# A change to a kernel

A Trainium2 kernel in raw Bass. Each change is traced through the code before it is run; then its result is given, and at the end why.

## The inputs

From the reference program:

~~~python
kernel_name = 'mk_recurrent_d2_jaxref_r8_695a0a'
~~~

The reference program's inputs, by name, type and shape:

~~~text
L0_attn_x: float32 [8, 512, 128]
L0_attn_Wq: float32 [128, 128]
L0_attn_Wk: float32 [128, 128]
L0_attn_Wv: float32 [128, 128]
L0_attn_Wo: float32 [128, 128]
L0_attn_bo: float32 [128]
L0_attn_gamma: float32 [128]
L0_attn_beta: float32 [128]
L0_ffn_router_w: float32 [8, 128]
L0_ffn_w1: float32 [8, 512, 128]
L0_ffn_b1: float32 [8, 512]
L0_ffn_w2: float32 [8, 128, 512]
L0_ffn_b2: float32 [8, 128]
L1_attn_Wqkv: float32 [384, 128]
L1_attn_bqkv: float32 [384]
L1_attn_Wd: float32 [128, 128]
L1_attn_bd: float32 [128]
L1_ffn_w_g: float32 [128, 8]
L1_ffn_c_fc: float32 [8, 128, 512]
L1_ffn_c_proj: float32 [8, 512, 128]
~~~

## The kernel

This version passes the check below. Parts that the changes do not touch are left out, as marked.

~~~python
from contextlib import ExitStack
from itertools import count
import concourse.bass as bass
import numpy as np
from concourse import mybir
P = 128
B, L, D = 8, 512, 128
T = B * L
NT = T // P
LT = L // P
E, H = 8, 512
HC = H // P
NH = 16
HD = D // NH
# ... lines 15 to 17 left out
OWN = 8
PRODS = 4
RING = 32
# ... lines 21 to 37 left out
class Chain:
    def __init__(self, eng, sem):
        self.eng, self.sem, self.n = eng, sem, 0
    def __call__(self, ins):
        self.n += 1
        ins.then_inc(self.sem, 1)
        self.eng.wait_ge(self.sem, self.n)
def tensors(nc, ctx):
    sems, stage = [], next(STAGES)
    def sb(name, shape, dt=F32):
        return ctx.enter_context(nc.sbuf_tensor(name, shape, dt))
    def sem(name):
        sems.append(nc.alloc_semaphore(f"{name}_{stage}"))
        return sems[-1]
# ... lines 52 to 57 left out
def normalise(nc, name, x_dram, x, xn, xnT, wg, ident, bank, loads=None):
    G = LT
    with ExitStack() as ctx:
        sb, sem = tensors(nc, ctx)
# ... lines 62 to 78 left out
        def _(dve):
            link = Chain(dve, dve_done)
            def statistics(g):
                s = slice(g * G, (g + 1) * G)
# ... lines 83 to 90 left out
                nc.vector.tensor_scalar(rstd[:, s], mv[:, s, 1], EPS, None, ALU.add).then_inc(var_ready, 1)
            def scale(g):
                dve.wait_ge(std_ready, g + 1)
                s = slice(g * G, (g + 1) * G)
                link(nc.vector.reciprocal(rstd[:, s], rstd[:, s]))
                for t in range(g * G, (g + 1) * G):
                    last = nc.vector.tensor_scalar(xn[:, t, :], x[:, t, :], mv[:, t, 0:1], rstd[:, t:t + 1],
                                                   ALU.subtract, ALU.mult)
# ... lines 99 to 105 left out
        def _(pe):
            def gate_logits(g):
                pe.wait_ge(copied, g + 1)
                for t in range(g * G, (g + 1) * G):
                    nc.tensor.matmul(bank[7][:, t * E:(t + 1) * E], xnT[:, t * P:(t + 1) * P], wg[:, :], start=True, stop=True)
# ... lines 111 to 121 left out
        def _(act):
# ... lines 123 to 126 left out
            for g in range(B):
# ... lines 128 to 130 left out
                nc.scalar.copy(xnT[:, g * L:(g + 1) * L], bank[g % 2][:, :]).then_inc(copied, 1)
def linear_attention(nc, xn, xnT, s, rows, mv, rstd, wk, wqv, wo, w_in, ident, bank):
    with ExitStack() as ctx:
        sb, sem = tensors(nc, ctx)
# ... lines 135 to 150 left out
        def _(pe):
            def project(b):
                if b >= 1:
                    pe.wait_ge(k_exp, b)
                nc.tensor.matmul(ps_k[:, :], wk[:, :], xnT[:, b * L:(b + 1) * L], start=True, stop=True).then_inc(k_mm, 1)
# ... lines 156 to 158 left out
                for t in range(LT):
                    last = nc.tensor.matmul(ps_qv[t // 2][:, (t % 2) * 256:(t % 2 + 1) * 256],
                                            xnT[:, b * L + t * P:b * L + (t + 1) * P],
                                            wqv[:, :, :].rearrange("p a d -> p (a d)"), start=True, stop=True)
                last.then_inc(qv_mm, 1)
            pe.wait_ge(w_in, 16 * 7)
# ... lines 165 to 206 left out
        def _(act):
            for b in range(B):
# ... lines 209 to 213 left out
                nc.scalar.activation(ek[:, :], ps_k[:, :], ACT.Exp, bias=neg_kmax[:, 0:1],
# ... lines 215 to 219 left out
                for i in range(2):
                    last = nc.scalar.copy(v[:, 2 * i:2 * i + 2, :],
# ... lines 222 to 227 left out
                for t in range(LT):
                    last = nc.scalar.activation(eq[:, t, :], ps_qv[t // 2][:, (t % 2) * 256:(t % 2) * 256 + P], ACT.Exp,
                                                bias=neg_qmax[:, t:t + 1], accum_out=qsum[:, b % 2, t:t + 1])
# ... lines 231 to 234 left out
                nc.scalar.copy(eqT[:, :], ps_qT[:, :]).then_inc(q_copied, 1)
# ... lines 236 to 238 left out
        def _(dve):
            link = Chain(dve, dve_done)
            def row(i):
                return rows[:, i:i + 1, :].broadcast_to([P, LT, D])
# ... lines 243 to 251 left out
            dve.wait_ge(w_in, 16 * 7)
# ... lines 253 to 262 left out
            for b in range(B):
# ... lines 264 to 274 left out
                nc.vector.tensor_scalar(cw[:, :], ps_c[:, P:2 * P], rk[:, 0:1], float(D) ** -0.5, ALU.mult,
# ... lines 276 to 280 left out
                for t in range(LT):
                    last = nc.vector.scalar_tensor_tensor(out=y[:, t, :], in0=ps_o[:, t * P:(t + 1) * P],
                                                          scalar=rq[:, t:t + 1], in1=xn[:, b * LT + t, :],
                                                          op0=ALU.mult, op1=ALU.add)
                last.then_inc(out_read, 1)
                dve.wait_ge(out_read, b + 1)
                link(nc.vector.tensor_tensor(y, y, row(0), ALU.add))
# ... lines 288 to 293 left out
            nc.vector.tensor_scalar(rstd[:, :], mv[:, :, 1], EPS, None, ALU.add).then_inc(var_ready, 1)
            dve.wait_ge(std_ready, 1)
            link(nc.vector.reciprocal(rstd[:, :], rstd[:, :]))
def finish_layernorm(nc, pool, done, part, b, s, rows, mv, rstd):
    if part == 0:
        if b:
            pool.wait_ge(done, b)
        for t in range(b * LT, (b + 1) * LT):
            last = nc.gpsimd.tensor_scalar(s[:, t, :], s[:, t, :], mv[:, t, 0:1], rstd[:, t:t + 1], ALU.subtract, ALU.mult)
        last.then_inc(done, 1)
    else:
        y = s[:, b * LT:(b + 1) * LT, :]
        for n, op in ((0, ALU.mult), (1, ALU.add)):
            pool.wait_ge(done, B + 2 * b + n)
            nc.gpsimd.tensor_tensor(y, y, rows[:, n + 1:n + 2, :].broadcast_to([P, LT, D]), op).then_inc(done, 1)
def gate(nc, name, capacity, cw, cwT_dram, const, bank, loads=None):
    with ExitStack() as ctx:
        sb, sem = tensors(nc, ctx)
        logit = sb(name + "logit", [P, NT, E])
# ... lines 313 to 315 left out
        oh = sb(name + "oh", [P, 2, E, NT])
        wt = sb(name + "wt", [P, 2, NT])
        gap = sb(name + "gap", [P, NT])
        cw2 = sb(name + "cw2", [P, E, NT])
        cwT = sb(name + "cwT", [P, 2, P])
        totals = sb(name + "totals", [P, 2, E, NT])
        before = sb(name + "before", [P, 2, E, NT])
        oh_ready = sem(name + "oh_ready")
        gap_ready, gap_exp, dve_done = sem(name + "gap_ready"), sem(name + "gap_exp"), sem(name + "dve_done")
        ranks_mm, cw_ready, cw_turned = sem(name + "ranks_mm"), sem(name + "cw_ready"), sem(name + "cw_turned")
        cw_copied, cw_out = sem(name + "cw_copied"), sem(name + "cw_out")
        block = ctx.enter_context(nc.Block())
        iota8, ones, upper, ident = const["iota8"], const["ones"], const["upper"], const["ident"]
        @block.sync
        def _(sp):
            if loads:
                loads(sp)
            if cwT_dram is not None:
                sp.wait_ge(cw_copied, 1)
                for h in range(2):
                    sp.dma_start(cwT_dram.rearrange("(h e) (t p) -> h (e t) p", h=2, p=P)[h],
                                 cwT[:, h, :]).then_inc(cw_out, 16)
                sp.wait_ge(cw_out, 32)
        @block.tensor
        def _(pe):
            if capacity:
                pe.wait_ge(oh_ready, 1)
                ohf = oh[:, :, :, :].rearrange("p k e t -> p (k e t)")
                nc.tensor.matmul(bank[1][:, :], upper[:, :], ohf, start=True, stop=True)
                nc.tensor.matmul(bank[2][:, :], ones[:, :], ohf, start=True, stop=True).then_inc(ranks_mm, 1)
            if cwT_dram is not None:
                pe.wait_ge(cw_ready, 1)
                for h in range(2):
                    last = nc.tensor.transpose(bank[3][:, h * P:(h + 1) * P],
                                               cw[:, h * 4:(h + 1) * 4, :].rearrange("p e t -> p (e t)"), ident[:, :])
                last.then_inc(cw_turned, 1)
        @block.scalar
        def _(act):
            act.wait_ge(gap_ready, 1)
            nc.scalar.activation(gap[:, :], gap[:, :], ACT.Exp).then_inc(gap_exp, 1)
        @block.vector
        def _(dve):
            link = Chain(dve, dve_done)
            link(nc.vector.tensor_copy(logit[:, :, :].rearrange("p t e -> p (t e)"), bank[7][:, 0:NT * E]))
            for t in range(NT):
                last = nc.vector.max(top[:, t, :], logit[:, t, :])
            link(last)
            for t in range(NT):
                last = nc.vector.max_index(idx[:, t, :], top[:, t, :], logit[:, t, :])
            link(last)
            nc.vector.tensor_tensor(gap[:, :], top[:, :, 1], top[:, :, 0], ALU.subtract).then_inc(gap_ready, 1)
            link(nc.vector.tensor_copy(idxf[:, :, :], idx[:, :, 0:2].rearrange("p t k -> p k t")))
            for k in range(2):
                last = nc.vector.tensor_tensor(oh[:, k, :, :], iota8[:, :].rearrange("p (e a) -> p e a", a=1).broadcast_to([P, E, NT]),
                                               idxf[:, k:k + 1, :].broadcast_to([P, E, NT]), ALU.is_equal)
            last.then_inc(oh_ready, 1)
            dve.wait_ge(oh_ready, 1)
            dve.wait_ge(gap_exp, 1)
            link(nc.vector.tensor_scalar(wt[:, 1, :], gap[:, :], 1.0, None, ALU.add))
            link(nc.vector.reciprocal(wt[:, 0, :], wt[:, 1, :]))
            link(nc.vector.tensor_tensor(wt[:, 1, :], gap[:, :], wt[:, 0, :], ALU.mult))
            if capacity:
                flat = "p k e t -> p (k e t)"
                dve.wait_ge(ranks_mm, 1)
                link(nc.vector.tensor_copy(totals[:, :, :, :].rearrange(flat), bank[2][:, :]))
                for k in range(2):
                    for e in range(E):
                        last = nc.vector.tensor_tensor_scan(before[:, k, e, :], ones[:, 0:NT], totals[:, k, e, :],
                                                            0.0 if k == 0 else before[:, 0, e, NT - 1:NT],
                                                            ALU.mult, ALU.add)
                    link(last)
                link(nc.vector.tensor_tensor(before[:, :, :, :], before[:, :, :, :], totals[:, :, :, :], ALU.subtract))
                link(nc.vector.tensor_tensor(before[:, :, :, :].rearrange(flat), before[:, :, :, :].rearrange(flat), bank[1][:, :], ALU.add))
                link(nc.vector.scalar_tensor_tensor(out=oh[:, :, :, :].rearrange(flat), in0=before[:, :, :, :].rearrange(flat),
                                                    scalar=float(capacity), in1=oh[:, :, :, :].rearrange(flat),
                                                    op0=ALU.is_lt, op1=ALU.mult))
            link(nc.vector.tensor_tensor(cw2[:, :, :], oh[:, 0, :, :], wt[:, 0:1, :].broadcast_to([P, E, NT]), ALU.mult))
            link(nc.vector.tensor_tensor(cw[:, :, :], oh[:, 1, :, :], wt[:, 1:2, :].broadcast_to([P, E, NT]), ALU.mult))
            nc.vector.tensor_tensor(cw[:, :, :], cw[:, :, :], cw2[:, :, :], ALU.add).then_inc(cw_ready, 1)
            if cwT_dram is not None:
                dve.wait_ge(cw_turned, 1)
# ... lines 397 to 590 stand in the diff
        self.nc, self.xnT, self.acc, self.cw, self.h = nc, xnT, acc, cw, hidden
        self.w1_dram, self.w2_dram = w1_dram, w2_dram
        self.up_banks, self.down_bank = up_banks, down_bank
        self.w1 = [sb(f"step_w1_{i}", [P, H]) for i in range(2)]
        self.w2 = [sb(f"step_w2_{i}", [P, HC, D]) for i in range(2)]
        self.term = sb("step_term", [P, 2, LT, D])
        self.w_in = [sem(f"step_w_in{i}") for i in range(2)]
        self.up_mm, self.gelu_done, self.down_mm = sem("step_up_mm"), sem("step_gelu"), sem("step_down_mm")
        self.term_done, self.acc_done = sem("step_term"), sem("step_acc")
    def load_expert(self, sp, e):
        if e >= 2:
            sp.wait_ge(self.down_mm, (e - 1) * self.NC)
        sp.dma_start(self.w1[e % 2][:, :], self.w1_dram[e]).then_inc(self.w_in[e % 2], 16)
        sp.dma_start(self.w2[e % 2][:, :, :], self.w2_dram[e].rearrange("(c p) d -> p c d", p=P)).then_inc(self.w_in[e % 2], 16)
    def up(self, pe, k):
        e, c = divmod(k, self.NC)
        pe.wait_ge(self.w_in[e % 2], 32 * (e // 2 + 1))
        for hc in range(HC):
            if k >= 1:
                pe.wait_ge(self.gelu_done, (k - 1) * HC + hc + 1)
            self.nc.tensor.matmul(self.up_banks[hc][:, :], self.w1[e % 2][:, hc * P:(hc + 1) * P],
                                  self.xnT[:, c * L:(c + 1) * L], start=True, stop=True).then_inc(self.up_mm, 1)
    def down(self, pe, k):
        e = k // self.NC
        pe.wait_ge(self.gelu_done, (k + 1) * HC)
        if k >= 1:
            pe.wait_ge(self.term_done, k)
        for j in range(LT):
            for hc in range(HC):
                last = self.nc.tensor.matmul(self.down_bank[:, j * P:(j + 1) * P], self.h[k % 2][:, hc, j * P:(j + 1) * P],
                                             self.w2[e % 2][:, hc, :], start=(hc == 0), stop=(hc == HC - 1))
        last.then_inc(self.down_mm, 1)
    def gelu(self, act, k):
        if k >= 2:
            act.wait_ge(self.down_mm, k - 1)
        for hc in range(HC):
            act.wait_ge(self.up_mm, k * HC + hc + 1)
            self.nc.scalar.activation(self.h[k % 2][:, hc, :], self.up_banks[hc][:, :], ACT.Gelu).then_inc(self.gelu_done, 1)
    def weigh(self, act, k):
        e, c = divmod(k, self.NC)
        if k >= self.NC + 2:
            act.wait_ge(self.acc_done, k - self.NC - 1)
        act.wait_ge(self.down_mm, k + 1)
        for j in range(LT):
            t = c * LT + j
            out = self.acc[:, t, :] if e == 0 else self.term[:, k % 2, j, :]
            last = self.nc.scalar.activation(out, self.down_bank[:, j * P:(j + 1) * P], ACT.Copy, scale=self.cw[:, e, t:t + 1])
        last.then_inc(self.term_done, 1)
    def add(self, pool, k):
        if k < self.NC:
            return
        c = k % self.NC
        pool.wait_ge(self.term_done, k + 1)
        if k > self.NC:
            pool.wait_ge(self.acc_done, k - self.NC)
        out = self.acc[:, c * LT:(c + 1) * LT, :]
        self.nc.gpsimd.tensor_tensor(out, out, self.term[:, k % 2, :, :], ALU.add).then_inc(self.acc_done, 1)
def combine(nc, name, x, s, acc, out, out_dram, stored, wait, ident, bank):
    with ExitStack() as ctx:
        sb, sem = tensors(nc, ctx)
        g = sb(name + "g", [P, 2, LT, P])
        turned, silu_done, prod_done, done = sem(name + "turned"), sem(name + "silu"), sem(name + "prod"), sem(name + "done")
        block = ctx.enter_context(nc.Block())
        @block.tensor
        def _(pe):
            for b in range(B if ident is not None else 0):
                if b >= 2:
                    pe.wait_ge(silu_done, b - 1)
                for t in range(LT):
                    last = nc.tensor.transpose(bank[b % 2][:, t * P:(t + 1) * P],
                                               acc[:, (b * LT + t) * P:(b * LT + t + 1) * P], ident[:, :])
                last.then_inc(turned, 1)
        @block.scalar
        def _(act):
            for b in range(B):
                if ident is not None:
                    act.wait_ge(turned, b + 1)
                    terms = bank[b % 2][:, :].rearrange("p (t d) -> p t d", t=LT)
                else:
                    terms = acc[:, b * LT:(b + 1) * LT, :]
# ... lines 671 to 674 left out
        def _(dve):
            for b in range(B):
                ts = slice(b * LT, (b + 1) * LT)
# ... lines 678 to 680 left out
                nc.vector.tensor_tensor(out[:, ts, :], g[:, b % 2, :, :], x[:, ts, :], ALU.add).then_inc(done, 1)
# ... lines 682 to 689 left out
def project_qkv(nc, xnT, wT, wsT, bias, rot, w_in, bank, k_stack, q_stack, vT_dram):
    with ExitStack() as ctx:
        sb, sem = tensors(nc, ctx)
        part = sb("rot_part", [P, 2, L])
# ... lines 694 to 709 left out
        def _(sp):
            sp.wait_ge(ones_set, 1)
            for b in range(B):
                sp.dma_start(k_stack[b, :, ROWS:].rearrange("h r s t -> r h (s t)"),
                             pad[:, :].rearrange("p (a q) -> p a q", a=1).broadcast_to([PAD, 2, NSLOT * L])).then_inc(pad_out, 16)
            for n in range(B // 2):
                sp.wait_ge(v_done, 2 * n + 2)
                sp.dma_start(vT_dram[:, 2 * n * L:(2 * n + 2) * L], v[:, n % 2, :, :].rearrange("p b t -> p (b t)")).then_inc(v_out[n % 2], 16)
                for b0, b1 in GROUPS:
                    if b1 not in (2 * n + 1, 2 * n + 2):
                        continue
                    for i, (stack, parts) in enumerate(((q_stack, Q_PARTS), (k_stack, K_PARTS))):
                        sp.wait_ge(split_done, 2 * (b1 - 1) + i + 1)
                        for term, p in enumerate(parts):
                            for hh in range(2):
                                sp.dma_start(stack[b0:b1, hh, term * HD:(term + 1) * HD].rearrange("b d s t -> (d s) b t"),
                                             split[64 * hh:64 * hh + 64, i, b0:b1, p, :]).then_inc(stacked, 16)
# ... lines 727 to 731 left out
        def _(pe):
            pe.wait_ge(w_in, 64)
            for b in range(B):
                rhs = xnT[:, b * L:(b + 1) * L]
                for n, i in enumerate((0, 3, 1, 4, 2)):
# ... lines 737 to 740 left out
                    lhsT = wT[:, i * D:(i + 1) * D] if i < 3 else wsT[:, (i - 3) * D:(i - 2) * D]
                    nc.tensor.matmul(bank[i][:, :], lhsT, rhs, start=True, stop=True).then_inc(mm, 1)
        @block.scalar
        def _(act):
            act.wait_ge(w_in, 64)
            for b in range(B):
                n = b // 2
                for i in range(2):
                    act.wait_ge(rotated, 2 * b + i + 1)
                    nc.scalar.copy(split[:, i, b, 0, :], qk[:, i, b % 2, :]).then_inc(hi_done, 1)
# ... lines 751 to 753 left out
                nc.scalar.activation(v[:, n % 2, b % 2, :], bank[2][:, :], ACT.Identity, bias=bias[:, 2:3]).then_inc(v_done, 1)
                for i in range(2):
                    act.wait_ge(rest_done, 2 * b + i + 1)
                    nc.scalar.copy(split[:, i, b, 1, :], rest[:, i, b % 2, :]).then_inc(mid_done, 1)
        @block.vector
        def _(dve):
            def rotate(b, i):
                d = qk[:, i, b % 2, :]
                dve.wait_ge(mm, 5 * b + 2 * i + 2)
                nc.vector.scalar_tensor_tensor(out=d, in0=bank[i][:, :], scalar=bias[:, i:i + 1], in1=rot[:, 0, :],
                                               op0=ALU.add, op1=ALU.mult)
                if b or i:
                    dve.wait_ge(rotated, 2 * b + i)
                nc.vector.scalar_tensor_tensor(out=part[:, i, :], in0=bank[3 + i][:, :], scalar=bias[:, 3 + i:4 + i],
                                               in1=rot[:, 1, :], op0=ALU.add, op1=ALU.mult).then_inc(part_done, 1)
                dve.wait_ge(part_done, 2 * b + i + 1)
                nc.vector.tensor_tensor(d, d, part[:, i, :], ALU.add).then_inc(rotated, 1)
            def lowest(b):
                for i in range(2):
                    dve.wait_ge(mid_done, 2 * b + i + 1)
                    nc.vector.tensor_tensor(split[:, i, b, 2, :], rest[:, i, b % 2, :],
                                            split[:, i, b, 1, :], ALU.subtract).then_inc(split_done, 1)
            dve.wait_ge(w_in, 64)
            for b in range(B):
# ... lines 778 to 781 left out
                for i in range(2):
                    dve.wait_ge(hi_done, 2 * b + i + 1)
                    nc.vector.tensor_tensor(rest[:, i, b % 2, :], qk[:, i, b % 2, :], split[:, i, b, 0, :],
                                            ALU.subtract).then_inc(rest_done, 1)
            lowest(B - 1)
def solve_attention(nc, A, Apos, xnT, acc, w, k_stack, q_stack, vT_dram, max_dram, sum_dram):
    bank, big, ident = w["bank"], w["big"], w["ident"]
    with ExitStack() as ctx:
        sb, sem = tensors(nc, ctx)
# ... lines 791 to 801 left out
        hidden = [shared[:, i * HC * L:(i + 1) * HC * L].rearrange("p (c t) -> p c t", c=HC) for i in range(2)]
# ... lines 803 to 812 left out
        steps = ExpertSteps(nc, sb, sem, xnT, acc, w["L1_ffn_c_fc"], w["L1_ffn_c_proj"], w["cw"], hidden,
                            bank[3:7], bank[7])
        with nc.Block() as block:
            @block.sync
            def _(sp):
                sp.dma_start(Rb[:, 0:2, :], w["masks"]).then_inc(c_in, 16)
                for i in range(2):
                    steps.load_expert(sp, i)
# ... lines 821 to 829 left out
        for I in range(-1, LT):
            attend(nc, I, A, vT_dram, ident, Kst, Qmax, Qexp, k_stack, q_stack, max_dram, sum_dram, mx, mxp, mxT,
                   masks, identb, Ed, Eoff, Apos, one, RT, Rb, bank, big)
            if I >= 0:
                solve_block(nc, I, Ed, Rb, rZ, Pn, prod, A, ident, bank, steps)
# ... lines 835 to 842 left out
def attend(nc, I, A, vT_dram, ident, Kst, Qmax, Qexp, k_stack, q_stack, max_dram, sum_dram, mx, mxp, mxT, masks,
# ... lines 844 to 849 left out
    with ExitStack() as ctx:
        sb, sem = tensors(nc, ctx)
        keys_in = [[sem(f"keys_in{i}_{half}") for half in range(2)] for i in range(2)]
# ... lines 853 to 874 left out
        def _(sp):
# ... lines 876 to 887 left out
            def load_keys(b, half):
                slots = slice(half * NSLOT // 2, (half + 1) * NSLOT // 2)
                sp.dma_start(Kst[b % 2][:, slots, 0:keys],
                             k_stack[b, :, :, slots, 0:keys].rearrange("h r s t -> (h r) s t")).then_inc(keys_in[b % 2][half], 16)
            def load_queries(b):
                for hh in range(2):
                    r = slice(64 * hh, 64 * hh + ROWS)
# ... lines 895 to 927 left out
        def _(pe):
            def exp_logits(b, s):
# ... lines 930 to 936 left out
                last = nc.tensor.matmul(out, identb[:, :], masks[:, 1:2, :].broadcast_to([P, 2, P]), start=False,
                                        stop=True, skip_group_check=True)
                last.then_inc(exp_mm, 1)
            def max_logits(b, n):
# ... lines 941 to 945 left out
                nc.tensor.matmul(diagonal, identb[:, :], masks[:, 0:1, :].broadcast_to([P, per_bank, P]), start=True,
# ... lines 947 to 970 left out
            for b in range(B):
                for s in range(NSLOT):
# ... lines 973 to 980 left out
                    if now and s % 2 == n_big - 2 and (b or s > 1):
                        sums(*divmod(b * LT + s // 2 - 1, LT))
# ... lines 983 to 990 left out
        def _(act):
            if I >= 1:
                keep_rows(nc, act, Apos, I - 1, bank[6:8], rows_turned, rows_kept)
            for n in range(B * NSLOT if now else 0):
                b, s = divmod(n, NSLOT)
# ... lines 996 to 1004 left out
        def _(dve):
            for b in range(B):
                if ahead:
                    cols = mx[:, 0, b * NH:(b + 1) * NH].rearrange("p (j s) -> p s j", j=2)
                    for n in range(n_max):
# ... lines 1010 to 1012 left out
                        out = cols[:, h // 2, h % 2:h % 2 + 1] if per_bank == 1 else cols[:, h // 2:(h + per_bank) // 2, :]
# ... lines 1014 to 1023 left out
            if ahead:
# ... lines 1025 to 1027 left out
                link(nc.vector.tensor_tensor(mx[:, 1, :], mx[:, 0, :], mxp[:, 0, :], ALU.subtract))
                link(nc.vector.tensor_copy(mxp[:, 1, :], mx[:, 1, :]))
                link(nc.vector.tensor_tensor(mx[:, 0, :], mx[:, 1, :], mxp[:, 1, :], ALU.subtract))
# ... lines 1031 to 1036 left out
        last = nc.tensor.transpose(banks[d // 4][:, (d % 4) * P:(d % 4 + 1) * P], A[:, d, I * P:(I + 1) * P], ident[:, :])
        if d % 4 == 3:
            last.then_inc(rows_turned, 1)
def keep_rows(nc, act, Apos, I, banks, rows_turned, rows_kept):
    rows = Apos[:, I * BH * (HD + 1):(I + 1) * BH * (HD + 1)].rearrange("p (b d) -> p d b", d=HD + 1)
    for i in range(2):
        act.wait_ge(rows_turned, i + 1)
        nc.scalar.copy(rows[:, 4 * i:4 * i + 4, :], banks[i][:, :].rearrange("p (d b) -> p d b", d=4)).then_inc(rows_kept, 1)
def row_cost(r):
    return 0.55 + 0.0083 * (r + 1)
def solve_block(nc, I, Ed, Rb, rZ, Pn, prod, A, ident, bank, steps):
    per = steps.NC * E // LT
# ... lines 1049 to 1052 left out
    with ExitStack() as ctx:
        sb, sem = tensors(nc, ctx)
# ... lines 1055 to 1060 left out
        def _(sp):
            if I:
                for i in range(2):
                    steps.load_expert(sp, 2 * I + i)
        @block.tensor
        def _(pe):
# ... lines 1067 to 1076 left out
            for k in range(per):
                steps.up(pe, k0 + k)
                for g in turned_by[k + 1]:
                    turn(g)
                steps.down(pe, k0 + k)
        @block.scalar
        def _(act):
            def copy(g):
                act.wait_ge(probs_turned, g + 1)
                if (g + 1) * GROUP > RING:
                    act.wait_ge(row_done, HD * ((g + 1) * GROUP - RING - 1))
                for i in range(GROUP):
                    r = g * GROUP + i
                    nc.scalar.activation(Pn[:, r % RING, 0:r + 1], bank[g % 2][:, i * P:i * P + r + 1], ACT.Copy,
                                         scale=rZ[:, r:r + 1]).then_inc(probs_in, 1)
            act.wait_ge(rz_done, 1)
            for g in turned_by[0]:
                copy(g)
            for k in range(per):
                steps.gelu(act, k0 + k)
                for g in turned_by[k + 1]:
                    copy(g)
                steps.weigh(act, k0 + k)
        @block.gpsimd
        def _(pool):
            def own_terms(g):
                ts = slice(t0 + g * OWN, t0 + (g + 1) * OWN)
                first = g * OWN % RING
                diag = Pn.rearrange("p i j -> p (i j)")[:, first * P + g * OWN:(first + OWN - 1) * P + (g + 1) * OWN:P + 1]
# ... lines 1106 to 1108 left out
                nc.gpsimd.tensor_tensor(A[:, :, ts], A[:, :, ts], diag.rearrange("p (a i) -> p a i", a=1).broadcast_to([P, HD, OWN]),
# ... lines 1110 to 1113 left out
                nc.gpsimd.tensor_tensor(A[:, :, ts], A[:, :, ts], Rb[:, 0:HD, g * OWN:(g + 1) * OWN],
                                        ALU.add).then_inc(own_done, 1)
            pool.wait_ge(rb_done, 1)
            g = 0
            for k in range(per + 1):
# ... lines 1119 to 1121 left out
                if k:
                    steps.add(pool, k0 + k - 1)
        @block.vector
        def _(dve):
            nc.vector.reciprocal(rZ[:, :], Rb[:, HD, :]).then_inc(rz_done, 1)
            dve.wait_ge(rz_done, 1)
            nc.vector.tensor_tensor(Rb[:, 0:HD, :], Rb[:, 0:HD, :], rZ[:, :].rearrange("p (a q) -> p a q", a=1).broadcast_to([P, HD, P]),
# ... lines 1129 to 1138 left out
def project_out(nc, x, x_dram, s, w, Apos):
    bank, ident = w["bank"], w["ident"]
    with ExitStack() as ctx:
        sb, sem = tensors(nc, ctx)
        wdT, bd, aT = sb("wdT", [P, D]), sb("bd", [P, D]), sb("aT", [P, T])
        rows = sb("rows_b", [P, 2, LT, P])
        x_in, w_in, picked = sem("x_in"), sem("wd_in"), sem("picked")
# ... lines 1146 to 1148 left out
        def _(sp):
            sp.dma_start(wdT[:, :], w["wdT"]).then_inc(w_in, 16)
            sp.dma_start(bd[:, :], w["bd"].rearrange("(a d) -> a d", a=1).broadcast_to([P, D])).then_inc(w_in, 16)
# ... lines 1152 to 1165 left out
        def _(pe):
# ... lines 1167 to 1174 left out
            pe.wait_ge(w_in, 32)
# ... lines 1176 to 1186 left out
        def _(act):
            for b in range(B):
                act.wait_ge(turned, b + 1)
                nc.scalar.copy(aT[:, b * L:(b + 1) * L], bank[2 + b % 2][:, :]).then_inc(copied, 1)
        @block.vector
        def _(dve):
            dve.wait_ge(w_in, 32)
            for b in range(B):
                dve.wait_ge(mm, b + 1)
                nc.vector.tensor_tensor(s[:, b * LT:(b + 1) * LT, :], bank[b % 2][:, :].rearrange("p (t d) -> p t d", t=LT),
                                        bd[:, :].rearrange("p (a d) -> p a d", a=1).broadcast_to([P, LT, D]),
                                        ALU.add).then_inc(read, 1)
def program(nc, w, cst, out):
    with ExitStack() as ctx:
        sb, sem = tensors(nc, ctx)
        big = [ctx.enter_context(nc.psum_tensor(f"banks{i}", [P, 1024], F32)) for i in range(4)]
        bank = [big[i // 2][:, (i % 2) * 512:(i % 2 + 1) * 512] for i in range(8)]
        cwT_dram = nc.dram_tensor("cwT_dram", (E, T), F32).ap()
        const = {n: sb(n + "_c", list(cst[n].shape)) for n in ("ident", "upper", "ones", "iota8")}
        wg = [sb(f"wg{i}", [P, E]) for i in range(2)]
# ... lines 1207 to 1216 left out
        xnT, cw = sb("xnT", [P, T]), sb("gate_cw", [P, E, NT])
        x_dram = nc.dram_tensor("x_dram", (B, L, D), F32).ap()
        vT_dram = nc.dram_tensor("vT_dram", (P, T), F32).ap()
# ... lines 1220 to 1224 left out
        with ExitStack() as layer:
            sb, sem = tensors(nc, layer)
            x_stored = sem("x_stored")
            x, s, acc = sb("x", [P, NT, D]), sb("s", [P, NT, D]), sb("acc", [P, T])
            rows, mv, rstd = sb("rows", [P, 3, D]), sb("ymv", [P, NT, 2]), sb("yrstd", [P, NT])
            with ExitStack() as part:
                sb, sem = tensors(nc, part)
                xn = sb("xn", [P, NT, D])
                wk, wqv, wo, w_in = sb("wk", [P, D]), sb("wqv", [P, 2, D]), sb("wo", [P, D]), sem("attn_w_in")
                def attention_weights(sp):
                    for dst, n in ((wk[:, :], "Wk"), (wqv[:, 0, :], "Wq"), (wqv[:, 1, :], "Wv"), (wo[:, :], "Wo")):
                        sp.dma_start(dst, w["L0_attn_" + n]).then_inc(w_in, 16)
                    for i, n in enumerate(("bo", "gamma", "beta")):
                        sp.dma_start(rows[:, i, :],
                                     w["L0_attn_" + n].rearrange("(a d) -> a d", a=1).broadcast_to([P, D])).then_inc(w_in, 16)
                normalise(nc, "n0_", w["L0_attn_x"], x, xn, xnT, wg[0], ident, bank, attention_weights)
                linear_attention(nc, xn, xnT, s, rows, mv, rstd, wk, wqv, wo, w_in, ident, bank)
            gate(nc, "g0_", None, cw, cwT_dram, const, bank)
            experts(nc, "e0_", xnT, acc, w["L0_w1T"], w["L0_w2T"], w["L0_b1T"], w["L0_ffn_b2"], cwT_dram, bank,
                    (s, rows, mv, rstd))
            combine(nc, "c0_", x, s, acc, x, x_dram, x_stored, False, ident, bank)
            sb, _ = tensors(nc, layer)
            normalise(nc, "n1_", None, x, sb("xn1", [P, NT, D]), xnT, wg[1], ident, bank,
                      lambda sp: sp.wait_ge(x_stored, 16 * B))
        acc = ctx.enter_context(nc.sbuf_tensor("acc1", [P, NT, D], F32))
        Apos = ctx.enter_context(nc.sbuf_tensor("Apos", [P, (LT * BH) * (HD + 1) + 32], F32))
        with ExitStack() as layer:
            sb, _ = tensors(nc, layer)
            A = sb("A", [P, HD, L])
            with ExitStack() as part:
                sb, sem = tensors(nc, part)
                wT, wsT = sb("wqkvT", [P, 3 * D]), sb("wswapT", [P, 2 * D])
                bias = sb("qkv_bias", [P, 5])
                rot = sb("rot", [P, 2, L])
                w_in = sem("qkv_w_in")
                def qkv_weights(sp):
                    for dst, n in ((wT[:, :], "wqkvT"), (wsT[:, :], "wswapT"), (bias[:, :], "qkv_bias"), (rot[:, :, :], "rot")):
                        sp.dma_start(dst, more[n]).then_inc(w_in, 16)
                gate(nc, "g1_", CAP, cw, None, const, bank, qkv_weights)
                project_qkv(nc, xnT, wT, wsT, bias, rot, w_in, bank, k_stack, q_stack, vT_dram)
            solve_attention(nc, A, Apos, xnT, acc, more, k_stack, q_stack, vT_dram, max_dram, sum_dram)
        with ExitStack() as layer:
            sb, sem = tensors(nc, layer)
            out_stored = sem("out_stored")
            x, s = sb("x1", [P, NT, D]), sb("s1", [P, NT, D])
            project_out(nc, x, x_dram, s, more, Apos)
            combine(nc, "c1_", x, s, acc, x, out, out_stored, True, None, bank)
def _layouts(a):
    w = {n: a[n] for n in ("L0_attn_x", "L0_attn_Wq", "L0_attn_Wk", "L0_attn_Wv", "L0_attn_Wo", "L0_attn_bo",
                           "L0_attn_gamma", "L0_attn_beta", "L0_ffn_b2")}
    w["L0_rwT"] = a["L0_ffn_router_w"].T
    w["L0_w1T"] = a["L0_ffn_w1"].transpose(0, 2, 1)
    w["L0_w2T"] = a["L0_ffn_w2"].transpose(0, 2, 1)
    w["L0_b1T"] = a["L0_ffn_b1"].reshape(E, HC, P).transpose(0, 2, 1)
    for n in ("L1_ffn_w_g", "L1_ffn_c_fc", "L1_ffn_c_proj"):
        w[n] = a[n]
    order = np.arange(D).reshape(NSLOT, 2, HD).transpose(1, 2, 0)
    swap = order[:, [1, 0, *range(2, HD)]].ravel()
    order = order.ravel()
    wq, wk, wv = a["L1_attn_Wqkv"].reshape(3, D, D)
    bq, bk, bv = a["L1_attn_bqkv"].reshape(3, D)
    w["wqkvT"] = np.concatenate([wq[order], wk[order], wv]).T
    w["wswapT"] = np.concatenate([wq[swap], wk[swap]]).T
    w["qkv_bias"] = np.stack([bq[order], bk[order], bv, bq[swap], bk[swap]], axis=1)
    w["wdT"] = a["L1_attn_Wd"].T
    w["bd"] = a["L1_attn_bd"]
    return w
def _constants():
# ... lines 1293 to 1298 left out
    return {
        "rot": rot.reshape(P, 2, L),
        "masks": np.stack([later, later.T], axis=1).astype(np.float32),
# ... lines 1302 to 1306 left out
def kernel(**inputs):
# ... lines 1308 to 1321 left out
    out = nc.dram_tensor("out_0_dram", (B, L, D), F32, kind="ExternalOutput").ap()
# ... lines 1323 to 1325 left out
~~~

## The check

Each version is built for the chip and then run in the instruction-level simulator with its race detector on. The run must end, and the outputs must be finite and agree with the reference within bounds. A version can fail by a data race, a semaphore race, a deadlock, NaN or inf, wrong values, a read of memory that it has not written, or a refusal by the build. The simulator fills memory that was never written with NaN and refuses most reads of bytes that still belong to an earlier tile. The race detector takes semaphore waits and drains, with what follows from them, as order. Queue order serves between TensorE's matmuls and transposes, except in the row-tile case below; on another engine it does not order a compute instruction's write after an earlier compute instruction's read, whatever the distance. It also counts as data races, when nothing orders them, two engines on one PSUM bank and 32-partition quadrant, reads included; two matmuls from different row tiles of one tiling mode into one bank and quadrant; and two Pool instructions in which different Q7 cores both read or both write the same 16 partitions, the cores being counted from each operand's start partition. A wait on an engine's compute instruction covers its earlier compute instructions. Most reads of SBUF or PSUM bytes last written under another tensor's name are refused, padding included.

## Change 1, to the kernel above

~~~diff
--- before.py
+++ after.py
@@ -397,194 +397,121 @@
                 nc.vector.tensor_copy(cwT[:, :, :].rearrange("p h q -> p (h q)"), bank[3][:, 0:2 * P]).then_inc(cw_copied, 1)
 def experts(nc, name, xnT, acc, w1_dram, w2_dram, b1_dram, b2_dram, cwT_dram, bank, finish):
     NC = T // L
-    HALVES = 2
-    HH = HC // HALVES
+    K = E * NC
     with ExitStack() as ctx:
         sb, sem = tensors(nc, ctx)
         w1 = [sb(f"{name}w1_{i}", [P, H]) for i in range(2)]
-        w2 = [sb(f"{name}w2_{i}", [P, H]) for i in range(2)]
-        ws = [sb(f"{name}ws_{i}", [P, 2, 2, H], F32R) for i in range(2)]
+        w2 = [sb(f"{name}w2_{i}", [P, HC, D]) for i in range(2)]
         b1 = [sb(f"{name}b1_{i}", [P, HC]) for i in range(2)]
         cwb = [sb(f"{name}cwb_{i}", [P, T]) for i in range(2)]
-        b2 = sb(name + "b2", [E, D])
-        x_hi, x_lo = sb(name + "x_hi", [P, T], F32R), sb(name + "x_lo", [P, T], F32R)
-        h = sb(name + "h", [P, HC, L])
-        hs = [sb(f"{name}hs{i}", [P, 2, HC, L], F32R) for i in range(2)]
-        cwT = cwb[1][0:E, :]
+        b2, cwT = sb(name + "b2", [E, D]), sb(name + "cwT", [E, T])
+        h = [sb(f"{name}h{i}", [P, HC, L]) for i in range(2)]
         term = sb(name + "term", [P, 2, L])
         w_in, aux_in = [sem(f"{name}w_in{i}") for i in range(2)], [sem(f"{name}aux_in{i}") for i in range(2)]
         b2_in, up_mm, gelu_done = sem(name + "b2_in"), sem(name + "up_mm"), sem(name + "gelu_done")
         down_mm, term_done, acc_done = sem(name + "down_mm"), sem(name + "term_done"), sem(name + "acc_done")
-        bias_mm, acc_set = sem(name + "bias_mm"), sem(name + "acc_set")
-        x_hi_done, x_lo_done, w_hi_done, w_split = sem(name + "x_hi"), sem(name + "x_lo_done"), sem(name + "w_hi"), sem(name + "w_split")
-        h_hi_done, h_split, finished = sem(name + "h_hi"), sem(name + "h_split"), sem(name + "finished")
+        bias_mm, acc_set, finished = sem(name + "bias_mm"), sem(name + "acc_set"), sem(name + "finished")
         block = ctx.enter_context(nc.Block())
-        def over_steps(step, eng):
-            for i in range(2):
-                for c in range(NC):
-                    step(0, i, c, i == 0)
-            with eng.Fori(1, E // 2) as pair:
-                for i in range(2):
-                    for c in range(NC):
-                        step(pair, i, c, False)
         @block.sync
         def _(sp):
-            def load_w(e, i):
-                sp.dma_start(w1[i][:, :], w1_dram[bass.ds(e, 1)].rearrange("a d h -> (a d) h")).then_inc(w_in[i], 16)
-                sp.dma_start(w2[i][:, :].rearrange("p (c d) -> p c d", c=HC),
-                             w2_dram[bass.ds(e, 1)].rearrange("a (c p) d -> p (a c) d", p=P)).then_inc(w_in[i], 16)
-            def load_aux(e, i):
-                sp.dma_start(b1[i][:, :], b1_dram[bass.ds(e, 1)].rearrange("a p c -> (a p) c")).then_inc(aux_in[i], 16)
-                sp.dma_start(cwb[i][:, :], cwT_dram[bass.ds(e, 1), :].broadcast_to([P, T])).then_inc(aux_in[i], 16)
-            load_w(0, 0)
+            def load_w(e):
+                i = e % 2
+                if e >= 2:
+                    sp.wait_ge(down_mm, (e - 1) * NC)
+                sp.dma_start(w1[i][:, :], w1_dram[e]).then_inc(w_in[i], 16)
+                sp.dma_start(w2[i][:, :, :], w2_dram[e].rearrange("(c p) d -> p c d", p=P)).then_inc(w_in[i], 16)
+            def load_aux(e):
+                i = e % 2
+                if e >= 2:
+                    sp.wait_ge(term_done, (e - 1) * NC)
+                sp.dma_start(b1[i][:, :], b1_dram[e]).then_inc(aux_in[i], 16)
+                sp.dma_start(cwb[i][:, :], cwT_dram[e:e + 1, :].broadcast_to([P, T])).then_inc(aux_in[i], 16)
+            load_w(0)
             sp.dma_start(b2[:, :], b2_dram).then_inc(b2_in, 16)
-            sp.dma_start(cwT, cwT_dram).then_inc(b2_in, 16)
-            load_aux(0, 0)
-            load_w(1, 1)
-            sp.wait_ge(bias_mm, NC)
-            load_aux(1, 1)
-            with sp.Fori(1, E // 2) as pair:
-                for i in range(2):
-                    e = pair * 2 + i
-                    sp.wait_ge(w_split, e - 1)
-                    load_w(e, i)
-                    sp.wait_ge(term_done, (e - 1) * NC)
-                    load_aux(e, i)
+            sp.dma_start(cwT[:, :], cwT_dram).then_inc(b2_in, 16)
+            load_aux(0)
+            load_w(1)
+            load_aux(1)
+            for e in range(2, E):
+                load_w(e)
+                load_aux(e)
         @block.tensor
         def _(pe):
-            def three(out, w, left, right, cols, start, stop):
-                for n, (a, b) in enumerate(((0, 0), (0, 1), (1, 0))):
-                    last = nc.tensor.matmul(out, w[:, left, a, cols], right[b], start=(start and n == 0), stop=(stop and n == 2))
-                return last
-            def up(pair, i, c, first):
-                k = (pair * 2 + i) * NC + c
-                if c == 0:
-                    pe.wait_ge(w_split, pair * 2 + i + 1)
-                if first:
-                    pe.wait_ge(x_lo_done, c + 1)
-                x = [t[:, c * L:(c + 1) * L] for t in (x_hi, x_lo)]
-                for hc in range(HC):
-                    if not (first and c == 0):
-                        pe.wait_ge(gelu_done, k * HC + (hc + 1 - HC))
-                    three(bank[hc][:, :], ws[i], 0, x, slice(hc * P, (hc + 1) * P), True, True).then_inc(up_mm, 1)
-            def down(pair, i, c, first):
-                k = (pair * 2 + i) * NC + c
-                pe.wait_ge(h_split, k * HALVES + HALVES)
-                if not first:
-                    pe.wait_ge(term_done, k - 1)
-                for hc in range(HC):
-                    last = three(bank[4 + c % 2][:, :], ws[i], 1, [hs[c % 2][:, j, hc, :] for j in range(2)],
-                                 slice(hc * P, (hc + 1) * P), hc == 0, hc == HC - 1)
-                last.then_inc(down_mm, 1)
-            def step(pair, i, c, first):
-                up(pair, i, c, first)
-                if c:
-                    down(pair, i, c - 1, first and c < 3)
-                elif i:
-                    down(pair, 0, NC - 1, False)
-                elif not first:
-                    down(pair - 1, 1, NC - 1, False)
-            pe.wait_ge(b2_in, 32)
-            for c in range(NC):
+            def bias(c):
                 if c >= 2:
                     pe.wait_ge(acc_set, c - 1)
                 nc.tensor.matmul(bank[6 + c % 2][:, :], b2[:, :], cwT[:, c * L:(c + 1) * L],
                                  start=True, stop=True).then_inc(bias_mm, 1)
-            over_steps(step, pe)
-            down(E // 2 - 1, 1, NC - 1, False)
+            def up(k):
+                e, c = divmod(k, NC)
+                if c == 0:
+                    pe.wait_ge(w_in[e % 2], 32 * (e // 2 + 1))
+                for hc in range(HC):
+                    if k:
+                        pe.wait_ge(gelu_done, (k - 1) * HC + hc + 1)
+                    nc.tensor.matmul(bank[hc][:, :], w1[e % 2][:, hc * P:(hc + 1) * P], xnT[:, c * L:(c + 1) * L],
+                                     start=True, stop=True).then_inc(up_mm, 1)
+            def down(k):
+                e = k // NC
+                pe.wait_ge(gelu_done, (k + 1) * HC)
+                if k >= 2:
+                    pe.wait_ge(term_done, k - 1)
+                for hc in range(HC):
+                    last = nc.tensor.matmul(bank[4 + k % 2][:, :], w2[e % 2][:, hc, :], h[k % 2][:, hc, :],
+                                            start=(hc == 0), stop=(hc == HC - 1))
+                last.then_inc(down_mm, 1)
+            pe.wait_ge(b2_in, 32)
+            for k in range(K):
+                up(k)
+                if k < NC:
+                    bias(k)
+                if k:
+                    down(k - 1)
+            down(K - 1)
         @block.scalar
         def _(act):
-            def step(pair, i, c, first):
-                k = (pair * 2 + i) * NC + c
+            for k in range(K):
+                e, c = divmod(k, NC)
                 if c == 0:
-                    act.wait_ge(aux_in[i], (pair + 1) * 32)
-                def gelu(hc):
-                    act.wait_ge(up_mm, k * HC + (hc + 1))
-                    if not (first and c == 0) and hc % HH == 0:
-                        act.wait_ge(h_split, k * HALVES + (hc // HH + 1 - HALVES))
-                    nc.scalar.activation(h[:, hc, :], bank[hc][:, :], ACT.Gelu, bias=b1[i][:, hc:hc + 1]).then_inc(gelu_done, 1)
-                def hi(half):
-                    act.wait_ge(gelu_done, k * HC + (half + 1) * HH)
-                    if half == 0 and not (first and c < 2):
-                        act.wait_ge(down_mm, k - 1)
-                    nc.scalar.copy(hs[c % 2][:, 0, half * HH:(half + 1) * HH, :], h[:, half * HH:(half + 1) * HH, :]).then_inc(h_hi_done, 1)
+                    act.wait_ge(aux_in[e % 2], 32 * (e // 2 + 1))
+                if k >= 2:
+                    act.wait_ge(down_mm, k - 1)
                 for hc in range(HC):
-                    gelu(hc)
-                    if hc >= HH and hc % HH == 0:
-                        hi(hc // HH - 1)
-                hi(HALVES - 1)
-            for c in range(NC):
-                nc.scalar.copy(x_hi[:, c * L:(c + 1) * L], xnT[:, c * L:(c + 1) * L]).then_inc(x_hi_done, 1)
-            over_steps(step, act)
+                    act.wait_ge(up_mm, k * HC + hc + 1)
+                    nc.scalar.activation(h[k % 2][:, hc, :], bank[hc][:, :], ACT.Gelu,
+                                         bias=b1[e % 2][:, hc:hc + 1]).then_inc(gelu_done, 1)
         @block.gpsimd
         def _(pool):
-            def step(pair, i, c, first):
-                k = (pair * 2 + i) * NC + c
+            pool.wait_ge(acc_set, NC)
+            for k in range(K):
+                e, c = divmod(k, NC)
                 pool.wait_ge(term_done, k + 1)
-                if not (first and c == 0):
+                if k:
                     pool.wait_ge(acc_done, k)
                 out = acc[:, c * L:(c + 1) * L]
-                nc.gpsimd.tensor_tensor(out, out, term[:, c % 2, :], ALU.add).then_inc(acc_done, 1)
-                if isinstance(pair, int):
-                    finish_layernorm(nc, pool, finished, i, c, *finish)
-            pool.wait_ge(acc_set, NC)
-            over_steps(step, pool)
+                nc.gpsimd.tensor_tensor(out, out, term[:, k % 2, :], ALU.add).then_inc(acc_done, 1)
+                if e < 2:
+                    finish_layernorm(nc, pool, finished, e, c, *finish)
         @block.vector
         def _(dve):
-            def split_w(pair, i, first):
-                e = pair * 2 + i
-                dve.wait_ge(w_in[i], (pair + 1) * 32)
-                if not first:
-                    dve.wait_ge(down_mm, (e - 1) * NC)
-                for n, w in enumerate((w1[i], w2[i])):
-                    nc.vector.tensor_copy(ws[i][:, n, 0, :], w[:, :]).then_inc(w_hi_done, 1)
-                for n, w in enumerate((w1[i], w2[i])):
-                    dve.wait_ge(w_hi_done, e * 2 + (n + 1))
-                    last = nc.vector.tensor_tensor(ws[i][:, n, 1, :], w[:, :], ws[i][:, n, 0, :], ALU.subtract)
-                last.then_inc(w_split, 1)
-            def weigh(pair, i, c, first):
-                k = (pair * 2 + i) * NC + c
+            def keep_bias(c):
+                dve.wait_ge(bias_mm, c + 1)
+                nc.vector.tensor_copy(acc[:, c * L:(c + 1) * L], bank[6 + c % 2][:, :]).then_inc(acc_set, 1)
+            def weigh(k):
+                e, c = divmod(k, NC)
                 if c == 0:
-                    dve.wait_ge(aux_in[i], (pair + 1) * 32)
-                if not (first and c < 2):
+                    dve.wait_ge(aux_in[e % 2], 32 * (e // 2 + 1))
+                if k >= 2:
                     dve.wait_ge(acc_done, k - 1)
                 dve.wait_ge(down_mm, k + 1)
-                nc.vector.tensor_tensor(term[:, c % 2, :], bank[4 + c % 2][:, :], cwb[i][:, c * L:(c + 1) * L],
+                nc.vector.tensor_tensor(term[:, k % 2, :], bank[4 + k % 2][:, :], cwb[e % 2][:, c * L:(c + 1) * L],
                                         ALU.mult).then_inc(term_done, 1)
-            def lo(pair, i, c, half):
-                k = (pair * 2 + i) * NC + c
-                dve.wait_ge(h_hi_done, k * HALVES + (half + 1))
-                part = slice(half * HH, (half + 1) * HH)
-                nc.vector.tensor_tensor(hs[c % 2][:, 1, part, :], h[:, part, :], hs[c % 2][:, 0, part, :],
-                                        ALU.subtract).then_inc(h_split, 1)
-            def step(pair, i, c, first):
-                for half in range(HALVES):
-                    lo(pair, i, c, half)
-                if c:
-                    weigh(pair, i, c - 1, first)
-                elif i:
-                    weigh(pair, 0, NC - 1, False)
-                elif not first:
-                    weigh(pair - 1, 1, NC - 1, False)
-                if c == 1 and i == 0 and not first:
-                    split_w(pair, 1, False)
-            def steps(pair, first):
-                for i in range(2):
-                    for c in range(NC):
-                        step(pair, i, c, first and i == 0)
-            split_w(0, 0, True)
-            for c in range(NC):
-                dve.wait_ge(x_hi_done, c + 1)
-                cs = slice(c * L, (c + 1) * L)
-                nc.vector.tensor_tensor(x_lo[:, cs], xnT[:, cs], x_hi[:, cs], ALU.subtract).then_inc(x_lo_done, 1)
-                dve.wait_ge(bias_mm, c + 1)
-                nc.vector.tensor_copy(acc[:, cs], bank[6 + c % 2][:, :]).then_inc(acc_set, 1)
-            split_w(0, 1, True)
-            steps(0, True)
-            with dve.Fori(1, E // 2) as pair:
-                split_w(pair, 0, False)
-                steps(pair, False)
-            weigh(E // 2 - 1, 1, NC - 1, False)
+            keep_bias(0)
+            keep_bias(1)
+            for k in range(K):
+                if k + 2 < NC:
+                    keep_bias(k + 2)
+                weigh(k)
 class ExpertSteps:
     NC = T // L
     def __init__(self, nc, sb, sem, xnT, acc, w1_dram, w2_dram, cw, hidden, up_banks, down_bank):
~~~

### Trace

1. Hunks, in order.
- Constants: `HALVES` and `HH` go, and `K = E * NC` comes (NC = 4096/512 = 8, so K = 64).
- Buffers: `ws`, `x_hi`, `x_lo`, `hs` go. `w2` becomes [P, HC, D], `h` becomes two [P, HC, L] buffers, and `cwT` gets its own [E, T] tensor.
- Semaphores: the split and `hi` semaphores go. `bias_mm`, `acc_set` and `finished` stay.
- `over_steps` and its `Fori` loops go, for Python loops.
- SP: `load_w(e)` waits on `down_mm`, `load_aux(e)` waits on `term_done`.
- PE: `bias(c)` into banks 6/7 moves inside the k loop. `up` reads `w1` and `xnT` in fp32, `down` reads `w2` and `h[k % 2]`.
- ACT: gelu only, into `h[k % 2]`.
- Pool: `wait_ge(acc_set, NC)`, then the adds and `finish_layernorm` for e < 2.
- DVE: `keep_bias` is interleaved with `weigh`, two ahead.

2. Space and operands. The old set per partition was about 4+4+16+32+0.5+32+8+32+4 = 132.5 KiB. The new one is 4+4+32+0.5+16+16+4 = 76.5 KiB plus small `b1`, so it shrinks. `b2` [8, 128] with `cwT[:, c*L:(c+1)*L]` [8, 512] gives [128, 512], one full bank. `w2[e % 2][:, hc, :]` [128, 128] with `h` [128, 512] also fills one bank. All operands are fp32, matmul inputs lie in SBUF and outputs in PSUM, and Pool touches only `acc`, `term` and the layer-norm SBUF tensors. Nothing here gives the build a reason to refuse.

3. First writers of new names. `cwT` is filled by `sp.dma_start(cwT[:, :], cwT_dram).then_inc(b2_in, 16)`, and PE does `wait_ge(b2_in, 32)` with exactly two DMAs feeding it. `cwT_dram` was written in the gate block, whose SP ends with `sp.wait_ge(cw_out, 32)`. `h[0]` is written by gelu(0) before down(0), which waits `gelu_done >= 4`. All are written before being read.

4. Weight reloads. Does load_w(2) overwrite `w1[0]` while it is read? It waits `down_mm >= 8`, reached by down(7). up(7) is earlier on PE, and a wait on an instruction covers the earlier ones. The last trip, e = 7, waits 48, reached by down(47), the last use of expert 5. `w_in[0]` holds 32 per expert, and expert 2's DMAs start only after PE passed the wait for 32. No mixing of increments.

5. Aux reloads. load_aux(2) waits `term_done >= 8`, reached by weigh(7), which follows down(7) and so gelu(7). Both `b1[0]` and `cwb[0]` are then free. SP issues load_aux(2) before load_w(3) blocks on `down_mm >= 16`, so expert 2's aux data does not sit behind expert 1's end. This queue order holds together.

6. PE and ACT, first trips.
- k=0: up(0) waits only `w_in`; bias(0).
- k=1: up(1) waits `gelu_done` 1..4, bias(1), down(0) waits `gelu_done >= 4`.
- k=2: up(2) waits 5..8; gelu(1) has no `down_mm` wait. bias(2) waits `acc_set >= 1`. down(1) waits `gelu_done >= 8`.
- ACT k=2 waits `down_mm >= 1`, given by down(0).
Bank hc is rewritten only after its gelu read, and banks 4/5 only after `term_done >= k - 1`. For bank 6, bias(2) waits keep_bias(0). These orders hold as far as the engines advance.

7. Does the bias interleaving on DVE let Pool start? Pool's first line is `pool.wait_ge(acc_set, NC)`, which is 8. `acc_set` is raised only by `keep_bias`, one each. `acc_done` is raised only by Pool's add, after that wait. DVE in program order:
- keep_bias(0): `acc_set` = 1. keep_bias(1): 2.
- k=0: keep_bias(2): 3; weigh(0) has no `acc_done` wait, `term_done` = 1.
- k=1: keep_bias(3): 4; weigh(1) likewise, `term_done` = 2.
- k=2: keep_bias(4): 5; weigh(2) executes `dve.wait_ge(acc_done, k - 1)`, that is `acc_done >= 1`.
keep_bias(5), (6), (7) stand behind that wait in the same stream, at k = 3, 4, 5. So `acc_set` stays at 5.

8. Can anything else release it? Pool needs 8 and has 5. `finish_layernorm` increments `finished`, not `acc_set` or `acc_done`, and comes after the wait anyway. The removed version did all eight `acc_set` increments before its first weigh, so its Pool wait of NC was reachable. In the new order DVE waits for Pool's first add and Pool waits for DVE's keep_bias(7). The cycle does not depend on timing.

9. Does DVE actually reach weigh(2)? keep_bias(4) needs `bias_mm >= 5`, so PE must reach bias(4) at k=4. At k=3, down(2) waits `term_done >= 1`, which is met. At k=4, up(4) waits `gelu_done` 13..16; gelu(3) waits `down_mm >= 2`, met by down(1). bias(4) waits `acc_set >= 3`, met. So `acc_set` reaches 5 and DVE stops at `acc_done >= 1`. PE follows: down(3) waits `term_done >= 2`, met. At k=5, up(5) is served by gelu(4) with `down_mm >= 3`, bias(5) passes on `acc_set >= 4`, and down(4) waits `term_done >= 3`, which never comes. SP is stopped in load_w(2) on `down_mm >= 8`. Every engine ends up waiting.

10. Is a race met earlier? `term[:, 0, :]` and `[:, 1, :]` are each written once before the stop. DVE's reads of banks 6/7 follow `bias_mm`, and PE's rewrites follow `acc_set`. ACT's rewrite of `h[k % 2]` follows `down_mm >= k - 1`, which covers down(k-2). `acc` is written by DVE in disjoint column blocks while Pool has not started. No unordered pair appears in the stretch that runs.

11. Weighing: one fault is found, and it is certain on every schedule. `pool.wait_ge(acc_set, NC)` wants 8, while DVE blocks in weigh(2) on `acc_done >= 1` with `acc_set` at 5. The space, load and bank checks show nothing met before it. The forecast is that the kernel hangs in the `experts` block.

Verdict before the run: it deadlocks (chance of passing: 2 in 100).

### Result

The version deadlocked.

~~~text
DeadlockException: Deadlock detected!
simulate(): machine quiescent with 40 timeline(s) still parked — deadlock:
  Core 0: DVE waits for PL, PL waits for DVE.
  Core 0: DVE is stuck at I-3130 (EventSemaphore, just before kernel.py:507): e0_acc_done_6 (Sem111) is 0 and must be >= 1. PL I-2851 (TensorTensor, kernel.py:492) would add 1, but comes 1 instruction after I-2850, where PL is stuck; 63 more instructions 
~~~

## Trying a fix

Step 7 found this: DVE, parked on `e0_acc_done_6` at 0 with 1 wanted, is in `weigh(2)`. PL I-2851 is Pool's first add, behind I-2850, the `acc_set` wait for 8. Step 8's cycle opens if each add waits only for its own column block.

~~~diff
--- before.py
+++ after.py
@@ -483,7 +483,8 @@
         @block.gpsimd
         def _(pool):
-            pool.wait_ge(acc_set, NC)
             for k in range(K):
                 e, c = divmod(k, NC)
+                if k < NC:
+                    pool.wait_ge(acc_set, k + 1)
                 pool.wait_ge(term_done, k + 1)
                 if k:
~~~

Add k needs `keep_bias(k)` and `weigh(k)`; DVE issues both before `weigh(k + 2)` asks for that add, so the cycle is gone. From k = 8 on, the earlier Pool waits already cover all eight blocks. `keep_bias` and the adds now overlap only in disjoint columns of `acc`. No space or increment count changes. The remaining risk is a later fault that the hang hid, since the reloads and later layers never ran; their counts recount cleanly. Chance of passing: 93 in 100.

The patched version passed the check.

The pass confirms that the hang is gone and that the bounds and race detector hold for the patched version (not run on a chip). The patch cures the fault: each add still follows the `keep_bias` of its own block. It gives up nothing of the change and adds no order. Issuing all eight `keep_bias` calls before DVE's k loop, together with all eight `bias` calls before PE's k loop, would also serve, but would take back the change's interleaving.

## Why change 1 failed

The rule comes from the code: a wait can never pass if increments it needs stand behind a wait for something that the waiter does only after its own wait. In the original kernel all eight `acc_set` increments came before the first `weigh`, so the full-count wait was reachable. Nothing in the cycle depends on timing, so a chip would hang too (not run).

The trace in hindsight. The forecast of a deadlock was right. Step 7 decided it, step 8 closed the other ways out, and step 9 showed that PE lets DVE get as far as `weigh(2)`; all three hold. Recounted, 132.5 and 76.5 KiB, the `gelu_done` range 13..16 and the reload wait of 48 hold as well. The pass of the patched version also settles the points on space, weight reloads, aux reloads and banks, so far as the simulator goes.

To carry over. When initial writes that used to finish before a loop are interleaved into it, recheck every wait on their count, full or partial, and run the producer up to its first wait for something that the consumer does only after its own wait, to see whether the count is reached by then.
